# A change to a kernel

A Trainium2 kernel in Tile for eight cores. Each change is traced through the code before it is run; then its result is given, and at the end why.

## The inputs

From the reference program:

~~~python
kernel_name = 'mk_early_fusion_d1_tok_img1024_r4_79979d'
~~~

The reference program's inputs, by name, type and shape, before any split over the cores:

~~~text
x: bfloat16 [16, 3, 96, 96]
txt: bfloat16 [16, 77, 256]
L0_tok_W: bfloat16 [768, 256]
L0_tok_b: bfloat16 [256]
L0_tok_cls_token: bfloat16 [1, 1, 256]
L0_tok_pos_embedding: bfloat16 [1, 37, 256]
L0_tok_gamma: bfloat16 [256]
L0_tok_beta: bfloat16 [256]
L0_attn_W_dq: bfloat16 [128, 256]
L0_attn_W_uq: bfloat16 [256, 128]
L0_attn_W_dkv: bfloat16 [128, 256]
L0_attn_W_uk: bfloat16 [256, 128]
L0_attn_W_uv: bfloat16 [256, 128]
L0_attn_W_o: bfloat16 [256, 256]
L0_ffn_w_gate: bfloat16 [1024, 256]
L0_ffn_w_up: bfloat16 [1024, 256]
L0_ffn_w_down: bfloat16 [256, 1024]
~~~

## The kernel

This version passes the check below.

~~~python
from contextlib import ExitStack
import ml_dtypes
import numpy as np
import concourse.bass as bass
import concourse.tile as tile
from concourse import mybir
F32 = mybir.dt.float32
BF = mybir.dt.bfloat16
HF = mybir.dt.float16
ALU = mybir.AluOpType
ACT = mybir.ActivationFunctionType
AX = mybir.AxisListType
T = 114
E = 256
NH = 16
MAGIC = 1536.0
GROUPS = [list(range(8))]
CORE8 = ("core_a", "core_b", "hbm")
def input_shard_spec():
    return {
        "x": (CORE8, None, None, None),
        "txt": (CORE8, None, None),
        "L0_ffn_w_gate": (CORE8, None),
        "L0_ffn_w_up": (CORE8, None),
        "L0_ffn_w_down": (None, CORE8),
    }
NC_ = 128 + 5 * T
def _positions():
    p0 = np.arange(T)
    p0[:100] = np.arange(100) + 1
    p0[100] = 0
    p1 = p0.copy()
    p1[:64] = np.arange(64) + 37
    p1[64:100] = np.arange(36) + 1
    return p0, p1
def _consts():
    c = np.zeros((128, NC_), np.float32)
    c[:, :128] = np.eye(128)
    for b, pos in enumerate(_positions()):
        ok = pos[None, :] <= pos[:, None]
        m = np.where(ok, 0.0, -1e30)
        o = 128 + T + 2 * T * b
        c[:T, o : o + T] = m
        c[:T, o + T : o + 2 * T] = m.T
    o = 128
    for i in range(36):
        for r in (i, 64 + i):
            c[i + 1, o + r] = 1
            c[37, o + r] = 1
    c[0, o + 100] = 1
    c[38, o + 100] = 1
    return c.astype(ml_dtypes.bfloat16)
def kernel(tc, ins, outs):
    nc = tc.nc
    out = outs[0]
    W = ins["L0_tok_W"]
    cst_dram = nc.inline_tensor(_consts(), name="cst")
    ET = mybir.EngineType
    with (
        ExitStack() as stack,
        tc.sbuf_pool(name="sb", bufs=1) as sb,
        tc.psum_pool(name="pa", bufs=1) as pa,
        tc.psum_pool(name="pb", bufs=2) as pb,
    ):
        S = [pa.tile([128, 512], F32, name="S%d" % i) for i in range(4)]
        def psq(name):
            return pb.tile([128, 512], F32, name=name, tag="q")
        def psg(name):
            return pb.tile([128, 512], F32, name=name, tag="g")
        def st_(shape, dt, name):
            return sb.tile(shape, dt, name=name)
        def mm(out, lhsT, rhs, start=True, stop=True):
            nc.tensor.matmul(out, lhsT, rhs, start=start, stop=stop, skip_group_check=True)
        manual = stack.enter_context(ExitStack())
        manual.enter_context(tc.manual_schedule(engines={ET.PE, ET.Activation, ET.DVE, ET.Pool}))
        warm = st_([128, 512], BF, "warm")
        nc.vector.memset(warm[:], 0.0)
        xr = st_([72, 768], BF, "xr")
        nc.sync.dma_start(out=xr[:], in_=ins["x"].rearrange("b c (r p) w -> (b c r) (p w)", p=8))
        cst = st_([128, NC_], BF, "cst")
        nc.scalar.dma_start(out=cst[:, 0 : 128 + T], in_=cst_dram[:, 0 : 128 + T])
        wt = st_([128, 6, E], BF, "wt")
        nc.sync.dma_start(out=wt[:], in_=W.rearrange("(n q) e -> q n e", q=128))
        pbc = st_([39, E], BF, "pbc")
        nc.scalar.dma_start(out=pbc[0:37, :], in_=ins["L0_tok_pos_embedding"][0, :, :])
        nc.gpsimd.dma_start(out=pbc[37:38, :], in_=ins["L0_tok_b"][:].unsqueeze(0))
        nc.gpsimd.dma_start(out=pbc[38:39, :], in_=ins["L0_tok_cls_token"][0, :, :])
        gam = st_([T, E], BF, "gam")
        nc.gpsimd.dma_start(out=gam[:], in_=ins["L0_tok_gamma"][:].partition_broadcast(T))
        tx = st_([T, 2, E], BF, "tx")
        beta = ins["L0_tok_beta"][:]
        txt = ins["txt"]
        fw = st_([128, 3, E], BF, "fw")
        nc.gpsimd.dma_start(out=tx[0:36, 0, :], in_=beta.partition_broadcast(36))
        nc.gpsimd.dma_start(out=fw[:, 0, :], in_=ins["L0_ffn_w_gate"][:, :])
        nc.gpsimd.dma_start(out=tx[100:101, :, :], in_=beta.partition_broadcast(2).unsqueeze(0))
        nc.gpsimd.dma_start(out=tx[64:100, 1, :], in_=beta.partition_broadcast(36))
        nc.gpsimd.dma_start(out=fw[:, 1, :], in_=ins["L0_ffn_w_up"][:, :])
        nc.gpsimd.dma_start(
            out=fw[:, 2, :].rearrange("p (a i) -> p a i", a=2),
            in_=ins["L0_ffn_w_down"].rearrange("(a p) i -> p a i", p=128),
        )
        wuq = st_([128, 2, 128], BF, "wuq")
        nc.sync.dma_start(out=wuq[:], in_=ins["L0_attn_W_uq"].rearrange("(a p) l -> p a l", p=128))
        wdq = st_([128, E], BF, "wdq")
        nc.sync.dma_start(out=wdq[:], in_=ins["L0_attn_W_dq"][:, :])
        nc.scalar.dma_start(out=tx[36:100, 0, :], in_=txt[0, 0:64, :])
        nc.scalar.dma_start(out=tx[0:64, 1, :], in_=txt[1, 0:64, :])
        nc.sync.dma_start(out=tx[101:T, :, :], in_=txt[:, 64:77, :].rearrange("b t e -> t b e"))
        wuk = st_([128, 2, 128], BF, "wuk")
        nc.sync.dma_start(out=wuk[:], in_=ins["L0_attn_W_uk"].rearrange("(a p) l -> p a l", p=128))
        wdkv = st_([128, E], BF, "wdkv")
        nc.sync.dma_start(out=wdkv[:], in_=ins["L0_attn_W_dkv"][:, :])
        wo = st_([128, 2, E], BF, "wo")
        nc.sync.dma_start(out=wo[:], in_=ins["L0_attn_W_o"].rearrange("(a p) j -> p a j", p=128))
        nc.sync.dma_start(out=cst[:, 128 + T :], in_=cst_dram[:, 128 + T :])
        wuv = st_([128, 2, 128], BF, "wuv")
        nc.gpsimd.dma_start(out=wuv[:], in_=ins["L0_attn_W_uv"].rearrange("(a p) l -> p a l", p=128))
        nc.scalar.preload_act_table_set("natural_log_exp_and_others")
        ident = cst[:, 0:128]
        sel = cst[0:39, 128 : 128 + T]
        o = 128 + T
        maskq = [cst[0:T, o + 2 * T * b : o + 2 * T * b + T] for b in range(2)]
        maskt = [cst[0:T, o + 2 * T * b + T : o + 2 * T * b + 2 * T] for b in range(2)]
        eps = st_([128, 1], F32, "eps")
        nc.vector.memset(eps[:], 1e-5)
        neghalf = st_([128, 1], F32, "neghalf")
        nc.vector.memset(neghalf[:], -0.5)
        onesf = st_([128, 128], F32, "onesf")
        nc.vector.memset(onesf[:], 1.0)
        mq = st_([128, 2, NH, 32], HF, "mq")
        mk = st_([128, 2, NH, 32], HF, "mk")
        nc.vector.memset(mq[:], 0.0)
        nc.vector.memset(mk[:], 0.0)
        negm = [st_([T, NH, 32], BF, "negm%d" % b) for b in range(2)]
        va = [st_([T, NH, 17], HF, "va%d" % b) for b in range(2)]
        for b in range(2):
            nc.vector.memset(negm[b][:], 0.0)
            nc.vector.memset(va[b][:, :, 16:17], 1.0)
        tall = st_([128, 8, 3], F32, "tall")
        wall = st_([128, 8, 3 * E], BF, "wall")
        oall = [st_([T, 8, E], BF, "oall%d" % b) for b in range(2)]
        cc = stack.enter_context(
            tc.collective(replica_groups=GROUPS, shared_outs=[tall[:], wall[:], oall[0][:], oall[1][:]], sems=4)
        )
        fill = psq("fill")
        def fillers(n, cols=512):
            for _ in range(n):
                mm(fill[:, 0:cols], warm[:, 0:128], warm[:, 0:cols])
        fillers(5)
        xr2 = st_([72, 6, 8, 16], BF, "xr2")
        nc.vector.tensor_copy(out=xr2[:], in_=xr[:].rearrange("q (p v s) -> q v p s", p=8, v=6))
        for v in range(6):
            mm(
                S[v // 3][:, 72 * (v % 3) : 72 * (v % 3) + 72], xr2[:, v].rearrange("q p s -> q (p s)"),
                ident[0:72, 0:72].rearrange("p (r h) -> p h r", h=2),
            )
        fillers(2)
        xT = st_([128, 72, 6], BF, "xT")
        for k in range(2):
            nc.vector.tensor_copy(
                out=xT[:, :, 3 * k : 3 * k + 3], in_=S[k][:, 0:216].rearrange("p (v r) -> p r v", v=3)
            )
        mm(S[2][0:T, 0:E], sel, pbc[:], True, False)
        for n in range(6):
            c, hf = n % 3, n // 3
            for b in range(2):
                r = 36 * hf + 18 * b + 6 * c
                mm(
                    S[2][64 * b : 64 * b + 36, 0:E], xT[:, r : r + 6, :].rearrange("p r v -> p (r v)"),
                    wt[:, 2 * c + hf, :], False, n == 5,
                )
        bsel = st_([T, 2], F32, "bsel")
        for b in range(2):
            nc.vector.tensor_reduce(
                out=bsel[:, b : b + 1], in_=ident[0:T, 64 * b : 64 * b + 36], axis=AX.X, op=ALU.add
            )
        nc.vector.tensor_scalar(
            out=bsel[:], in0=bsel[:], scalar1=ident[0:T, 100:101], scalar2=None, op0=ALU.add
        )
        kone = st_([128, 1], F32, "kone")
        nc.vector.tensor_reduce(
            out=kone[:], in_=ident.rearrange("p (i r) -> p i r", r=32)[:, :, 16:17], axis=AX.XY, op=ALU.add
        )
        identh = st_([128, 128], HF, "identh")
        nc.vector.tensor_copy(out=identh[:], in_=ident)
        part = st_([128, 3], F32, "part")
        def absum(i):
            nc.vector.tensor_reduce(
                out=part[:, i : i + 1], in_=fw[:, i, :], axis=AX.X, op=ALU.add, apply_absolute_value=True
            )
        absum(0)
        def rstd_act(var, name):
            ln = st_([T, 1], F32, name + "l")
            nc.scalar.activation(out=ln[:], in_=var, func=ACT.Ln, bias=eps[0:T, :])
            r = st_([T, 1], F32, name)
            nc.scalar.activation(out=r[:], in_=ln[:], func=ACT.Exp, scale=-0.5)
            return r
        wuqT = st_([128, E], BF, "wuqT")
        pu_ = psg("pu_")
        for a in range(2):
            mm(pu_[:, 128 * a : 128 * a + 128], wuq[:, a, :], ident)
        nc.scalar.copy(out=wuqT[:], in_=pu_[:, 0:E])
        fillers(2)
        pB = psg("pB")
        mqT = st_([128, 2, E], HF, "mqT")
        for jb in range(2):
            mm(pB[:, 256 * jb : 256 * jb + 256], wuqT[:, 128 * jb : 128 * jb + 128], wdq[:])
        pA = psg("pA")
        for cb in range(2):
            mm(pA[:, 256 * cb : 256 * cb + 256], wdq[:, 128 * cb : 128 * cb + 128], wuqT[:])
        fillers(3)
        h = st_([T, 2, E], F32, "h")
        st0 = st_([T, 6], F32, "st0")
        nc.vector.bn_stats(out=st0[:], in_=S[2][0:T, 0:E])
        mv0 = st_([T, 2], F32, "mv0")
        nc.vector.bn_aggr(out=mv0[:], in_=st0[:])
        t0 = st_([T, E], F32, "t0")
        nc.vector.scalar_tensor_tensor(
            out=t0[:], in0=S[2][0:T, 0:E], scalar=mv0[:, 0:1], in1=gam[:], op0=ALU.subtract, op1=ALU.mult
        )
        r0 = rstd_act(mv0[:, 1:2], "r0")
        nc.scalar.copy(out=mqT[:].rearrange("p k e -> p (k e)"), in_=pB[:])
        rb = st_([T, 2], F32, "rb")
        nc.vector.tensor_scalar(out=rb[:], in0=bsel[:], scalar1=r0[:], scalar2=None, op0=ALU.mult)
        x1 = [st_([T, E], HF, "x1%d" % b) for b in range(2)]
        m1 = [st_([T, 2], F32, "m1%d" % b) for b in range(2)]
        s1 = [st_([T, 6], F32, "s1%d" % b) for b in range(2)]
        r1 = [None, None]
        x1T = [st_([128, 2, T], HF, "x1T%d" % b) for b in range(2)]
        def blend(b):
            nc.vector.scalar_tensor_tensor(
                out=h[:, b, :], in0=t0[:], scalar=rb[:, b : b + 1], in1=tx[:, b, :], op0=ALU.mult, op1=ALU.add
            )
        def stats(b):
            nc.vector.bn_stats(out=s1[b][:], in_=h[:, b, :])
            nc.vector.bn_aggr(out=m1[b][:], in_=s1[b][:])
            r1[b] = rstd_act(m1[b][:, 1:2], "r1%d" % b)
        def normed(b):
            nc.vector.tensor_scalar(
                out=x1[b][:], in0=h[:, b, :], scalar1=m1[b][:, 0:1], scalar2=r1[b][:], op0=ALU.subtract, op1=ALU.mult
            )
        def x1t(b):
            px = psg("px%d" % b)
            for a in range(2):
                mm(px[:, a * T : a * T + T], x1[b][:, 128 * a : 128 * a + 128], identh[0:T, 0:T])
            nc.vector.tensor_copy(out=x1T[b][:].rearrange("p a t -> p (a t)"), in_=px[:, 0 : 2 * T])
        keffT = st_([128, E], HF, "keffT")
        for jb in range(2):
            mm(S[3][:, 0:E], wuk[:, jb, :], mqT[:, jb, :], jb == 0, jb == 1)
        fillers(2)
        blend(0)
        nc.scalar.copy(out=keffT[:], in_=S[3][:, 0:E])
        stats(0)
        nc.scalar.mul(out=mq[:, :, :, 0:16], in_=pA[:].rearrange("p (k h d) -> p k h d", k=2, d=16), mul=0.25)
        pD = psg("pD")
        for cb in range(2):
            mm(pD[:, 256 * cb : 256 * cb + 256], wdkv[:, 128 * cb : 128 * cb + 128], keffT[:])
        nc.scalar.copy(out=mk[:, :, :, 0:16], in_=pD[:].rearrange("p (k h d) -> p k h d", k=2, d=16))
        fillers(3)
        normed(0)
        blend(1)
        x1t(0)
        fillers(1)
        stats(1)
        woT = st_([128, 2, E], BF, "woT")
        normed(1)
        absum(1)
        absum(2)
        qT = [st_([128, 4 * T], HF, "qT%d" % b) for b in range(2)]
        q2 = [st_([128, 4 * T], HF, "q2%d" % b) for b in range(2)]
        kT = [st_([128, 4 * T], HF, "kT%d" % b) for b in range(2)]
        pq = [psq("pq%d" % b) for b in range(2)]
        def qk(b):
            pk = psg("pk%d" % b)
            for m, p in ((mk, pk), (mq, pq[b])):
                for c in range(4):
                    for kc in range(2):
                        mm(
                            p[:, c * T : c * T + T], m[:, kc, 4 * c : 4 * c + 4, :].rearrange("p h d -> p (h d)"),
                            x1T[b][:, kc, :], c == 0 and kc == 0, kc == 1,
                        )
            nc.vector.tensor_scalar(
                out=kT[b][:], in0=pk[:, 0 : 4 * T], scalar1=kone[:], scalar2=None, op0=ALU.add
            )
            nc.scalar.copy(out=qT[b][:], in_=pq[b][:, 0 : 4 * T])
        def vv(b):
            pv = psg("pv%d" % b)
            for kc in range(2):
                mm(pv[0:T, 0:E], x1T[b][:, kc, :], mv[:, kc, :], kc == 0, kc == 1)
            nc.scalar.copy(out=va[b][:, :, 0:16], in_=pv[0:T, 0:E].rearrange("p (h d) -> p h d", d=16))
        def mask(i, m):
            mm(S[i][0:T, 0 : 4 * T], ident[0:T, 0:T], m.unsqueeze(1).to_broadcast([T, 4, T]), True, False)
        def scores(ii, lhs, rhs):
            for c in range(4):
                ct = slice(c * T, c * T + T)
                for i in ii:
                    r = slice(32 * i, 32 * i + 32)
                    mm(S[i][0:T, ct], lhs[r, ct], rhs[r, ct], False, c == 3)
        def row_max(b, i):
            nc.vector.tensor_reduce(
                out=negm[b][:].rearrange("p (c i) r -> p c i r", i=4)[:, :, i, 16],
                in_=S[i][0:T, 0 : 4 * T].rearrange("p (c k) -> p c k", c=4),
                axis=AX.X, op=ALU.max, negate=True,
            )
        def sub_max(b):
            for c in range(4):
                mm(
                    pq[b][:, c * T : c * T + T], negm[b][:, 4 * c : 4 * c + 4, :].rearrange("p h r -> p (h r)"),
                    ident[0:T, 0:T], False, True,
                )
            nc.scalar.copy(out=q2[b][:], in_=pq[b][:, 0 : 4 * T])
        ex = [st_([T, 4, 4 * T], BF, "ex%d" % b) for b in range(2)]
        py = [None, None]
        def expo(b, i):
            nc.scalar.activation(out=ex[b][:, i, :], in_=S[i][0:T, 0 : 4 * T], func=ACT.Exp)
        def pvmm(b, ii):
            for i in ii:
                for c in range(4):
                    hh = 4 * c + i
                    mm(py[b][0:T, 17 * hh : 17 * hh + 17], ex[b][:, i, c * T : c * T + T], va[b][:, hh, :])
        qk(0)
        x1t(1)
        for kc in range(2):
            for a in range(2):
                mm(
                    S[0][:, 256 * kc + 128 * a : 256 * kc + 128 * a + 128],
                    wo[:, a, 128 * kc : 128 * kc + 128], ident,
                )
        nc.scalar.copy(out=woT[:].rearrange("p k e -> p (k e)"), in_=S[0][:])
        mm(S[3][:, 0:3], onesf[:], part[:])
        tot = st_([128, 3], F32, "tot")
        nc.scalar.copy(out=tot[:], in_=S[3][:, 0:3])
        inc = cc.remote_dma_broadcast_einops(tall[:], tot[:], remote_sem=cc.sems[0], repeat="R p f -> S p R f")
        cc.wait_inc(cc.sems[0], inc, acquire=[tall[:]])
        wT = st_([128, 3, E], BF, "wT")
        for i in range(3):
            for a in range(2):
                mm(
                    S[1 + i // 2][:, 256 * (i % 2) + 128 * a : 256 * (i % 2) + 128 * a + 128],
                    fw[:, i, 128 * a : 128 * a + 128], ident,
                )
        nc.scalar.copy(out=wT[:, 0:2, :], in_=S[1][:].rearrange("p (i e) -> p i e", i=2))
        nc.scalar.copy(out=wT[:, 2, :], in_=S[2][:, 0:E])
        for i in (3, 0, 1, 2):
            mask(i, maskq[0])
        scores(range(4), qT[0], kT[0])
        row_max(0, 0)
        row_max(0, 1)
        qk(1)
        row_max(0, 2)
        row_max(0, 3)
        veff = st_([128, E], HF, "veff")
        mv = st_([128, 2, E], HF, "mv")
        pF = psg("pF")
        for jb in range(2):
            mm(pF[:, 0:E], wuv[:, jb, :], woT[:, jb, :], jb == 0, jb == 1)
        nc.scalar.copy(out=veff[:], in_=pF[:, 0:E])
        for i in (0, 1):
            mask(i, maskq[1])
        scores((0, 1), qT[1], kT[1])
        row_max(1, 0)
        row_max(1, 1)
        pE = psg("pE")
        for cb in range(2):
            mm(pE[:, 256 * cb : 256 * cb + 256], wdkv[:, 128 * cb : 128 * cb + 128], veff[:])
        nc.scalar.copy(out=mv[:].rearrange("p k e -> p (k e)"), in_=pE[:])
        for i in (2, 3):
            mask(i, maskq[1])
        scores((2, 3), qT[1], kT[1])
        row_max(1, 2)
        row_max(1, 3)
        sub_max(0)
        wmean = st_([128, 3], F32, "wmean")
        nc.vector.tensor_reduce(out=wmean[:], in_=tall[:].rearrange("p r f -> p f r"), axis=AX.X, op=ALU.add)
        nc.vector.tensor_scalar(
            out=wmean[:], in0=wmean[:], scalar1=1.0 / (1024 * 256), scalar2=1e-5, op0=ALU.mult, op1=ALU.max
        )
        thr = st_([128, 2, 3], F32, "thr")
        for k in range(2):
            nc.vector.tensor_scalar(
                out=thr[:, k, :], in0=wmean[:], scalar1=0.5 - k, scalar2=None, op0=ALU.mult
            )
        sgn = st_([128, 2, 3, E], BF, "sgn")
        tern = st_([128, 3, E], BF, "tern")
        for i in range(3):
            for k in range(2):
                nc.vector.tensor_scalar(
                    out=sgn[:, k, i, :], in0=wT[:, i, :], scalar1=thr[:, k, i : i + 1], scalar2=None,
                    op0=(ALU.is_gt, ALU.is_lt)[k],
                )
        nc.vector.tensor_tensor(out=tern[:], in0=sgn[:, 0], in1=sgn[:, 1], op=ALU.subtract)
        inc = cc.remote_dma_broadcast_einops(
            wall[:], tern[:].rearrange("p a o -> p (a o)"), remote_sem=cc.sems[1], repeat="R p f -> S p R f"
        )
        cc.wait_inc(cc.sems[1], inc, acquire=[wall[:]])
        vv(0)
        for p in ((0, 1), (2, 3)):
            for i in p:
                mask(i, maskt[0])
            scores(p, kT[0], q2[0])
            for i in p:
                expo(0, i)
            if p[0] == 0:
                vv(1)
        sub_max(1)
        py[0] = psg("py0")
        pvmm(0, (0, 1))
        for p in ((0, 1), (2, 3)):
            for i in p:
                mask(i, maskt[1])
            scores(p, kT[1], q2[1])
            for i in p:
                expo(1, i)
            if p[0] == 0:
                pvmm(0, (2, 3))
        py[1] = psg("py1")
        nc.scalar.preload_act_table(ACT.Silu)
        fill2 = psq("fill2")
        for _ in range(4):
            mm(fill2[:], warm[:, 0:128], warm[:])
        pvmm(1, range(4))
        h1 = [st_([T, E], F32, "h1%d" % b) for b in range(2)]
        obuf = st_([T, 2, E], BF, "obuf")
        wv = wall[:].rearrange("p r (t f) -> p r t f", t=3)
        xqT = [st_([128, 2, T], BF, "xqT%d" % b) for b in range(2)]
        sg = [st_([T, 3], F32, "sg%d" % b) for b in range(2)]
        sl = [st_([T, 2, 512], F32, "sl%d" % b) for b in range(2)]
        z = [st_([T, 2, 512], F32, "z%d" % b) for b in range(2)]
        zq = [st_([T, 2, 512], HF, "zq%d" % b) for b in range(2)]
        zT = [st_([128, 8, T], BF, "zT%d" % b) for b in range(2)]
        def small(n, name):
            return st_([T, n], F32, name)
        xqs = [None, None]
        pyv, rs, s2, m2, r2, d, am, qs, qr, sx, ama, rc, qz, sz, sd, pzs = ([None, None] for _ in range(16))
        def alloc(b):
            n = "%d" % b
            pyv[b] = py[b][0:T, 0 : 17 * NH].rearrange("p (h d) -> p h d", d=17)
            rs[b] = small(NH, "rs" + n)
            s2[b], m2[b] = small(6, "s2" + n), small(2, "m2" + n)
            for one, w, nm in (
                (r2, 1, "r2"), (am, 1, "am"), (qs, 1, "qs"), (qr, 1, "qr"), (sx, 1, "sx"), (ama, 2, "ama"),
                (rc, 2, "rc"), (qz, 1, "qz"), (sz, 1, "sz"), (sd, 1, "sd"), (d, E, "d"),
            ):
                one[b] = small(w, nm + n)
            xqs[b] = st_([T, E], HF, "xq" + n)
        def head_norm(b):
            nc.vector.reciprocal(out=rs[b][:], in_=pyv[b][:, :, 16])
            nc.vector.tensor_tensor(
                out=h1[b][:].rearrange("p (h d) -> p h d", d=16), in0=pyv[b][:, :, 0:16],
                in1=rs[b][:].unsqueeze(2).to_broadcast([T, NH, 16]), op=ALU.mult,
            )
        def stats2(b):
            nc.vector.tensor_add(out=h1[b][:], in0=h1[b][:], in1=h[:, b, :])
            nc.vector.bn_stats(out=s2[b][:], in_=h1[b][:])
            nc.vector.bn_aggr(out=m2[b][:], in_=s2[b][:])
            nc.gpsimd.tensor_scalar(
                out=r2[b][:], in0=m2[b][:, 1:2], scalar1=1e-5, scalar2=1e-10, op0=ALU.add, op1=ALU.mult
            )
            nc.gpsimd.tensor_tensor(out=r2[b][:], in0=r2[b][:], in1=neghalf[0:T], op=ALU.pow)
            nc.vector.tensor_scalar(
                out=d[b][:], in0=h1[b][:], scalar1=m2[b][:, 0:1], scalar2=None, op0=ALU.subtract
            )
        def amax2(b):
            nc.vector.tensor_reduce(out=am[b][:], in_=d[b][:], axis=AX.X, op=ALU.max, apply_absolute_value=True)
        def quant2(b):
            nc.vector.reciprocal(out=qs[b][:], in_=am[b][:])
            nc.vector.tensor_scalar(
                out=qr[b][:], in0=qs[b][:], scalar1=r2[b][:], scalar2=127.0, op0=ALU.min, op1=ALU.mult
            )
            nc.vector.tensor_scalar(
                out=xqs[b][:], in0=d[b][:], scalar1=qr[b][:], scalar2=MAGIC, op0=ALU.mult, op1=ALU.add
            )
            nc.gpsimd.tensor_scalar(
                out=sx[b][:], in0=am[b][:], scalar1=r2[b][:], scalar2=1.0, op0=ALU.mult, op1=ALU.max
            )
            nc.gpsimd.tensor_scalar(
                out=sg[b][:], in0=wmean[0:T, :], scalar1=sx[b][:], scalar2=1e-5 / 127.0, op0=ALU.mult, op1=ALU.mult
            )
        pxq = [None, None]
        def xq_t(b):
            pxq[b] = psg("pxq%d" % b)
            for a in range(2):
                mm(pxq[b][:, a * T : a * T + T], xqs[b][:, 128 * a : 128 * a + 128], identh[0:T, 0:T])
        def xq_evac(b):
            nc.vector.tensor_scalar(
                out=xqT[b][:].rearrange("p a t -> p (a t)"), in0=pxq[b][:, 0 : 2 * T], scalar1=MAGIC, scalar2=None,
                op0=ALU.subtract,
            )
        def gate_up(b, hf):
            for t in range(2):
                for kc in range(2):
                    mm(
                        S[2 * hf + t][0:T, :], xqT[b][:, kc, :],
                        wv[:, 4 * hf : 4 * hf + 4, t, 128 * kc : 128 * kc + 128], kc == 0, kc == 1,
                    )
            nc.scalar.activation(
                out=sl[b][:, hf, :], in_=S[2 * hf][0:T, :], func=ACT.Silu, scale=sg[b][:, 0:1]
            )
        def zmul(b, hf):
            nc.vector.scalar_tensor_tensor(
                out=z[b][:, hf, :], in0=S[2 * hf + 1][0:T, :], scalar=sg[b][:, 1:2], in1=sl[b][:, hf, :],
                op0=ALU.mult, op1=ALU.mult,
            )
        def zmax(b, hf):
            nc.vector.tensor_reduce(
                out=ama[b][:, hf : hf + 1], in_=z[b][:, hf, :], axis=AX.X, op=ALU.max, apply_absolute_value=True
            )
        def zscale0(b):
            nc.vector.reciprocal(out=rc[b][:, 0:1], in_=ama[b][:, 0:1])
            nc.vector.tensor_scalar(out=rc[b][:, 0:1], in0=rc[b][:, 0:1], scalar1=1e5, scalar2=None, op0=ALU.min)
        def zscale1(b):
            nc.vector.reciprocal(out=rc[b][:, 1:2], in_=ama[b][:, 1:2])
            nc.vector.tensor_scalar(
                out=qz[b][:], in0=rc[b][:, 1:2], scalar1=rc[b][:, 0:1], scalar2=127.0, op0=ALU.min, op1=ALU.mult
            )
            nc.gpsimd.tensor_scalar(
                out=sz[b][:], in0=ama[b][:, 1:2], scalar1=ama[b][:, 0:1], scalar2=1e-5, op0=ALU.max, op1=ALU.max
            )
            nc.gpsimd.tensor_scalar(
                out=sd[b][:], in0=sz[b][:], scalar1=wmean[0:T, 2:3], scalar2=1.0 / 127.0, op0=ALU.mult, op1=ALU.mult
            )
            nc.vector.tensor_scalar(
                out=zq[b][:, 0, :], in0=z[b][:, 0, :], scalar1=qz[b][:], scalar2=MAGIC, op0=ALU.mult, op1=ALU.add
            )
            nc.scalar.activation(
                out=zq[b][:, 1, :], in_=z[b][:, 1, :], func=ACT.Copy, scale=qz[b][:], bias=MAGIC
            )
        def zq_t(b):
            pzs[b] = [psq("pz%d%d" % (b, hf)) for hf in range(2)]
            for hf in range(2):
                for a in range(4):
                    mm(pzs[b][hf][:, a * T : a * T + T], zq[b][:, hf, 128 * a : 128 * a + 128], identh[0:T, 0:T])
        def z_evac(b, hf):
            o = zT[b][:, 4 * hf : 4 * hf + 4, :].rearrange("p a t -> p (a t)")
            i = pzs[b][hf][:, 0 : 4 * T]
            if hf == 0:
                nc.vector.tensor_scalar(out=o, in0=i, scalar1=MAGIC, scalar2=None, op0=ALU.subtract)
            else:
                nc.scalar.activation(out=o, in_=i, func=ACT.Copy, bias=-MAGIC)
        pd = [None, None]
        def down(b):
            pd[b] = psg("pd%d" % b)
            for a in range(8):
                mm(pd[b][0:T, 0:E], zT[b][:, a, :], wv[:, a, 2, :], a == 0, a == 7)
        def result(b):
            nc.vector.scalar_tensor_tensor(
                out=obuf[:, b, :], in0=pd[b][0:T, 0:E], scalar=sd[b][:], in1=h1[b][:], op0=ALU.mult, op1=ALU.add
            )
        def send(b):
            inc = cc.remote_dma_broadcast_einops(
                oall[b][:], obuf[:, b, :], remote_sem=cc.sems[2 + b], repeat="R p f -> S p R f"
            )
            cc.wait_inc(cc.sems[2 + b], inc, acquire=[oall[b][:]])
            oo = out.rearrange("(r b) t e -> b t r e", b=2)[b]
            if b == 0:
                nc.sync.dma_start(out=oo[1:101], in_=oall[b][0:100])
            else:
                nc.sync.dma_start(out=oo[37:101], in_=oall[b][0:64])
                nc.scalar.dma_start(out=oo[1:37], in_=oall[b][64:100])
            nc.sync.dma_start(out=oo[0:1], in_=oall[b][100:101])
            nc.scalar.dma_start(out=oo[101:T], in_=oall[b][101:T])
        def fillers2(n):
            for _ in range(n):
                mm(fill2[:], warm[:, 0:128], warm[:])
        alloc(0)
        alloc(1)
        head_norm(0)
        stats2(0)
        amax2(0)
        quant2(0)
        fillers2(9)
        xq_t(0)
        head_norm(1)
        xq_evac(0)
        fillers2(1)
        gate_up(0, 0)
        gate_up(0, 1)
        stats2(1)
        zmul(0, 0)
        amax2(1)
        zmax(0, 0)
        zscale0(0)
        quant2(1)
        xq_t(1)
        zmul(0, 1)
        xq_evac(1)
        zmax(0, 1)
        zscale1(0)
        gate_up(1, 0)
        zq_t(0)
        z_evac(0, 0)
        z_evac(0, 1)
        gate_up(1, 1)
        zmul(1, 0)
        down(0)
        zmax(1, 0)
        result(0)
        send(0)
        zscale0(1)
        zmul(1, 1)
        zmax(1, 1)
        zscale1(1)
        zq_t(1)
        z_evac(1, 0)
        z_evac(1, 1)
        down(1)
        result(1)
        send(1)
~~~

## The check

Each version is built for the chip and then run in the instruction-level simulator with its race detector on. The run must end, and the outputs must be finite and agree with the reference within bounds. A version can fail by a data race, a semaphore race, a deadlock, NaN or inf, wrong values, a read of memory that it has not written, or a refusal by the build. The simulator fills memory that was never written with NaN and refuses most reads of bytes that still belong to an earlier tile. Tile gives a tile its slot at its first write; tiles of one tag take their slots in the order in which the code first writes them, while other ready work may be reordered; a deadlock over slots is found when the kernel is built.

## Change 1, to the kernel above

~~~diff
--- before.py
+++ after.py
@@ -80,7 +80,9 @@
         cst = st_([128, NC_], BF, "cst")
         nc.scalar.dma_start(out=cst[:, 0 : 128 + T], in_=cst_dram[:, 0 : 128 + T])
         wt = st_([128, 6, E], BF, "wt")
-        nc.sync.dma_start(out=wt[:], in_=W.rearrange("(n q) e -> q n e", q=128))
+        Wv = W.rearrange("(n q) e -> q n e", q=128)
+        nc.sync.dma_start(out=wt[:, 0:3, :], in_=Wv[:, 0:3, :])
+        nc.sync.dma_start(out=wt[:, 3:6, :], in_=Wv[:, 3:6, :])
         pbc = st_([39, E], BF, "pbc")
         nc.scalar.dma_start(out=pbc[0:37, :], in_=ins["L0_tok_pos_embedding"][0, :, :])
         nc.gpsimd.dma_start(out=pbc[37:38, :], in_=ins["L0_tok_b"][:].unsqueeze(0))
@@ -161,15 +163,15 @@
             nc.vector.tensor_copy(
                 out=xT[:, :, 3 * k : 3 * k + 3], in_=S[k][:, 0:216].rearrange("p (v r) -> p r v", v=3)
             )
-        mm(S[2][0:T, 0:E], sel, pbc[:], True, False)
         for n in range(6):
-            c, hf = n % 3, n // 3
+            c, hf = n // 2, n % 2
             for b in range(2):
                 r = 36 * hf + 18 * b + 6 * c
                 mm(
                     S[2][64 * b : 64 * b + 36, 0:E], xT[:, r : r + 6, :].rearrange("p r v -> p (r v)"),
-                    wt[:, 2 * c + hf, :], False, n == 5,
+                    wt[:, n, :], n == 0, False,
                 )
+        mm(S[2][0:T, 0:E], sel, pbc[:], False, True)
         bsel = st_([T, 2], F32, "bsel")
         for b in range(2):
             nc.vector.tensor_reduce(
@@ -177,6 +179,9 @@
             )
         nc.vector.tensor_scalar(
             out=bsel[:], in0=bsel[:], scalar1=ident[0:T, 100:101], scalar2=None, op0=ALU.add
+        )
+        nc.vector.tensor_scalar(
+            out=bsel[:], in0=bsel[:], scalar1=1e4, scalar2=1e4, op0=ALU.mult, op1=ALU.subtract
         )
         kone = st_([128, 1], F32, "kone")
         nc.vector.tensor_reduce(
@@ -219,10 +224,14 @@
         nc.vector.scalar_tensor_tensor(
             out=t0[:], in0=S[2][0:T, 0:E], scalar=mv0[:, 0:1], in1=gam[:], op0=ALU.subtract, op1=ALU.mult
         )
-        r0 = rstd_act(mv0[:, 1:2], "r0")
+        rb = st_([T, 2], F32, "rb")
+        ln0 = st_([T, 1], F32, "ln0")
+        nc.scalar.activation(out=ln0[:], in_=mv0[:, 1:2], func=ACT.Ln, bias=eps[0:T, :])
+        for b in range(2):
+            nc.scalar.activation(
+                out=rb[:, b : b + 1], in_=ln0[:], func=ACT.Exp, scale=-0.5, bias=bsel[:, b : b + 1]
+            )
         nc.scalar.copy(out=mqT[:].rearrange("p k e -> p (k e)"), in_=pB[:])
-        rb = st_([T, 2], F32, "rb")
-        nc.vector.tensor_scalar(out=rb[:], in0=bsel[:], scalar1=r0[:], scalar2=None, op0=ALU.mult)
         x1 = [st_([T, E], HF, "x1%d" % b) for b in range(2)]
         m1 = [st_([T, 2], F32, "m1%d" % b) for b in range(2)]
         s1 = [st_([T, 6], F32, "s1%d" % b) for b in range(2)]
@@ -253,20 +262,38 @@
         nc.scalar.copy(out=keffT[:], in_=S[3][:, 0:E])
         stats(0)
         nc.scalar.mul(out=mq[:, :, :, 0:16], in_=pA[:].rearrange("p (k h d) -> p k h d", k=2, d=16), mul=0.25)
+        absum(1)
+        absum(2)
+        woT = st_([128, 2, E], BF, "woT")
+        for kc in range(2):
+            for a in range(2):
+                mm(
+                    S[0][:, 256 * kc + 128 * a : 256 * kc + 128 * a + 128],
+                    wo[:, a, 128 * kc : 128 * kc + 128], ident,
+                )
         pD = psg("pD")
         for cb in range(2):
             mm(pD[:, 256 * cb : 256 * cb + 256], wdkv[:, 128 * cb : 128 * cb + 128], keffT[:])
+        wT = st_([128, 3, E], BF, "wT")
+        for i in range(3):
+            for a in range(2):
+                mm(
+                    S[1 + i // 2][:, 256 * (i % 2) + 128 * a : 256 * (i % 2) + 128 * a + 128],
+                    fw[:, i, 128 * a : 128 * a + 128], ident,
+                )
+        mm(S[3][:, 0:3], onesf[:], part[:])
+        tot = st_([128, 3], F32, "tot")
+        nc.scalar.copy(out=tot[:], in_=S[3][:, 0:3])
+        inc = cc.remote_dma_broadcast_einops(tall[:], tot[:], remote_sem=cc.sems[0], repeat="R p f -> S p R f")
+        cc.wait_inc(cc.sems[0], inc, acquire=[tall[:]])
         nc.scalar.copy(out=mk[:, :, :, 0:16], in_=pD[:].rearrange("p (k h d) -> p k h d", k=2, d=16))
-        fillers(3)
+        nc.scalar.copy(out=woT[:].rearrange("p k e -> p (k e)"), in_=S[0][:])
         normed(0)
         blend(1)
         x1t(0)
         fillers(1)
         stats(1)
-        woT = st_([128, 2, E], BF, "woT")
-        normed(1)
-        absum(1)
-        absum(2)
+        nc.scalar.copy(out=wT[:, 0:2, :], in_=S[1][:].rearrange("p (i e) -> p i e", i=2))
         qT = [st_([128, 4 * T], HF, "qT%d" % b) for b in range(2)]
         q2 = [st_([128, 4 * T], HF, "q2%d" % b) for b in range(2)]
         kT = [st_([128, 4 * T], HF, "kT%d" % b) for b in range(2)]
@@ -320,36 +347,44 @@
                     hh = 4 * c + i
                     mm(py[b][0:T, 17 * hh : 17 * hh + 17], ex[b][:, i, c * T : c * T + T], va[b][:, hh, :])
         qk(0)
-        x1t(1)
-        for kc in range(2):
-            for a in range(2):
-                mm(
-                    S[0][:, 256 * kc + 128 * a : 256 * kc + 128 * a + 128],
-                    wo[:, a, 128 * kc : 128 * kc + 128], ident,
-                )
-        nc.scalar.copy(out=woT[:].rearrange("p k e -> p (k e)"), in_=S[0][:])
-        mm(S[3][:, 0:3], onesf[:], part[:])
-        tot = st_([128, 3], F32, "tot")
-        nc.scalar.copy(out=tot[:], in_=S[3][:, 0:3])
-        inc = cc.remote_dma_broadcast_einops(tall[:], tot[:], remote_sem=cc.sems[0], repeat="R p f -> S p R f")
-        cc.wait_inc(cc.sems[0], inc, acquire=[tall[:]])
-        wT = st_([128, 3, E], BF, "wT")
-        for i in range(3):
-            for a in range(2):
-                mm(
-                    S[1 + i // 2][:, 256 * (i % 2) + 128 * a : 256 * (i % 2) + 128 * a + 128],
-                    fw[:, i, 128 * a : 128 * a + 128], ident,
-                )
-        nc.scalar.copy(out=wT[:, 0:2, :], in_=S[1][:].rearrange("p (i e) -> p i e", i=2))
+        normed(1)
         nc.scalar.copy(out=wT[:, 2, :], in_=S[2][:, 0:E])
         for i in (3, 0, 1, 2):
             mask(i, maskq[0])
+        x1t(1)
         scores(range(4), qT[0], kT[0])
+        wmean = st_([128, 3], F32, "wmean")
+        nc.vector.tensor_reduce(out=wmean[:], in_=tall[:].rearrange("p r f -> p f r"), axis=AX.X, op=ALU.add)
+        nc.vector.tensor_scalar(
+            out=wmean[:], in0=wmean[:], scalar1=1.0 / (1024 * 256), scalar2=1e-5, op0=ALU.mult, op1=ALU.max
+        )
+        thr = st_([128, 2, 3], F32, "thr")
+        for k in range(2):
+            nc.vector.tensor_scalar(
+                out=thr[:, k, :], in0=wmean[:], scalar1=0.5 - k, scalar2=None, op0=ALU.mult
+            )
+        sgn = st_([128, 2, 3, E], BF, "sgn")
+        tern = st_([128, 3, E], BF, "tern")
+        def signs(eng, i):
+            for k in range(2):
+                eng.tensor_scalar(
+                    out=sgn[:, k, i, :], in0=wT[:, i, :], scalar1=thr[:, k, i : i + 1], scalar2=None,
+                    op0=(ALU.is_gt, ALU.is_lt)[k],
+                )
+        for i in (2, 1):
+            signs(nc.gpsimd, i)
+            nc.gpsimd.tensor_tensor(out=tern[:, i, :], in0=sgn[:, 0, i, :], in1=sgn[:, 1, i, :], op=ALU.subtract)
         row_max(0, 0)
         row_max(0, 1)
         qk(1)
         row_max(0, 2)
         row_max(0, 3)
+        signs(nc.vector, 0)
+        nc.vector.tensor_tensor(out=tern[:, 0, :], in0=sgn[:, 0, 0, :], in1=sgn[:, 1, 0, :], op=ALU.subtract)
+        inc = cc.remote_dma_broadcast_einops(
+            wall[:], tern[:].rearrange("p a o -> p (a o)"), remote_sem=cc.sems[1], repeat="R p f -> S p R f"
+        )
+        cc.wait_inc(cc.sems[1], inc, acquire=[wall[:]])
         veff = st_([128, E], HF, "veff")
         mv = st_([128, 2, E], HF, "mv")
         pF = psg("pF")
@@ -371,29 +406,6 @@
         row_max(1, 2)
         row_max(1, 3)
         sub_max(0)
-        wmean = st_([128, 3], F32, "wmean")
-        nc.vector.tensor_reduce(out=wmean[:], in_=tall[:].rearrange("p r f -> p f r"), axis=AX.X, op=ALU.add)
-        nc.vector.tensor_scalar(
-            out=wmean[:], in0=wmean[:], scalar1=1.0 / (1024 * 256), scalar2=1e-5, op0=ALU.mult, op1=ALU.max
-        )
-        thr = st_([128, 2, 3], F32, "thr")
-        for k in range(2):
-            nc.vector.tensor_scalar(
-                out=thr[:, k, :], in0=wmean[:], scalar1=0.5 - k, scalar2=None, op0=ALU.mult
-            )
-        sgn = st_([128, 2, 3, E], BF, "sgn")
-        tern = st_([128, 3, E], BF, "tern")
-        for i in range(3):
-            for k in range(2):
-                nc.vector.tensor_scalar(
-                    out=sgn[:, k, i, :], in0=wT[:, i, :], scalar1=thr[:, k, i : i + 1], scalar2=None,
-                    op0=(ALU.is_gt, ALU.is_lt)[k],
-                )
-        nc.vector.tensor_tensor(out=tern[:], in0=sgn[:, 0], in1=sgn[:, 1], op=ALU.subtract)
-        inc = cc.remote_dma_broadcast_einops(
-            wall[:], tern[:].rearrange("p a o -> p (a o)"), remote_sem=cc.sems[1], repeat="R p f -> S p R f"
-        )
-        cc.wait_inc(cc.sems[1], inc, acquire=[wall[:]])
         vv(0)
         for p in ((0, 1), (2, 3)):
             for i in p:
@@ -569,7 +581,7 @@
         stats2(0)
         amax2(0)
         quant2(0)
-        fillers2(9)
+        fillers2(3)
         xq_t(0)
         head_norm(1)
         xq_evac(0)
@@ -595,12 +607,12 @@
         zmul(1, 0)
         down(0)
         zmax(1, 0)
-        result(0)
-        send(0)
         zscale0(1)
         zmul(1, 1)
         zmax(1, 1)
         zscale1(1)
+        result(0)
+        send(0)
         zq_t(1)
         z_evac(1, 0)
         z_evac(1, 1)
~~~

### Trace

1. The hunks, in order.
 - `wt` is loaded by two sync DMAs, `wt[:, 0:3, :]` and `wt[:, 3:6, :]`.
 - Patch embedding in `S[2]` cols 0:256: the `sel`/`pbc` matmul moves from first (start) to last (no start). The patch matmuls start at `n == 0`, and their order becomes `c, hf = n // 2, n % 2`.
 - `bsel` gets `*1e4 - 1e4`.
 - `r0` and the multiply go; `rb` now comes from `ln0` and two Exp activations biased by `bsel`.
 - The `woT` and `wT` transposes, `absum(1)`, `absum(2)`, the `part` total and the `tall` broadcast (`cc.sems[0]`) move before `normed(0)`; they use `S[0..3]`.
 - `normed(1)` moves after `qk(0)`, and `x1t(1)` after the masks of sample 0.
 - `wmean`, `thr`, `sgn`, `tern` and the `wall` broadcast (`cc.sems[1]`) move earlier; rows 2 and 1 are computed on Pool, row 0 on DVE.
 - `fillers2(9)` becomes 3; `result(0)`/`send(0)` move after `zscale1(1)`.

2. `wt` indices. The old index is `2 * c + hf`. With `c = n // 2, hf = n % 2`, n=0 gives (0,0) and index 0, n=3 gives (1,1) and 3, n=5 gives (2,1) and 5. So `wt[:, n, :]` is the same weight, and `r = 36*hf + 18*b + 6*c` follows the same pair. The halves 0:3 and 3:6 cover all six slabs. This closes.

3. `S[2]` accumulation: does every row that is later read hold a defined sum?
 - The readers are `nc.vector.bn_stats(out=st0[:], in_=S[2][0:T, 0:E])` and the `t0` instruction, both on rows 0..113.
 - Earlier writers: the x transposes use `S[v // 3]`, v 0..5, so only `S[0]` and `S[1]`. Fillers write `fill`; `pu_`, `pB`, `pA` are tag g. `pa` has bufs=1 and each S tile has its own name. So nothing printed writes `S[2]` before this hunk.
 - n=0, b=0: output `S[2][0:36, 0:256]`, start True, M=36. The zero region is ceil(36/32)*32 = 64 partitions, 0..63; their bits are cleared and data is kept. Rows 0..35 get data.
 - n=0, b=1: output rows 64..99, start True. Partitions 64..127 are cleared; rows 64..99 get data.
 - n=1..5 add to the same rows.
 - Last: `mm(S[2][0:T, 0:E], sel, pbc[:], False, True)` writes rows 0..113 with no start.

4. What are the bits on rows 36..63 and 100..113 at that last matmul? The Trainium skill (PSUM) states that a matmul write sets the bit for the whole 32-partition quadrant at each output column, including inactive partitions of a written quadrant, whose data stays untouched; a later matmul without start into them accumulates onto stale data. The write of rows 0..35 reaches quadrants 0..31 and 32..63, so rows 36..63 have set bits over cols 0:256. The write of rows 64..99 reaches 64..95 and 96..127, so rows 100..113 do too.
 - The last matmul therefore adds on rows 36..63 and 100..113. The stale content there is memory never written, filled with NaN.
 - Under a per-element reading of the bits those rows would be clear and overwritten, giving the intended zeros and CLS sum. The PSUM page reports that reading as contradicted by measurement on trn2.
 - In the old order the start matmul covered rows 0..113 first, so every row had data before an accumulate.

5. Does a bad row reach an output? Row 100 is the CLS row: `bsel` is 0 there, and `h` takes `t0 * rb + tx`. Rows 36..63 of sample 0 hold text: `rb` there should be 0, but `mv0` from NaN gives NaN through Ln and Exp, and NaN in `t0` times any value is NaN. So `h[36:64, 0, :]` and `h[100, :, :]` become NaN; `x1`, the scores and `oall` follow. This is NaN on the way and in the output.

6. `bsel`/`rb` arithmetic. A selected row has 1*1e4 - 1e4 = 0, so Exp(-0.5 ln(var+eps)) is the rstd. An unselected row has bias -1e4, so Exp gives 0. The bias is a `[T,1]` F32 pointer, legal. `bsel` is written on DVE before `rb` on ACT. This closes for finite variance.

7. Transposes into `S[0..3]`. `S[0]` was last read by the `xT` copy; `S[1]` likewise; `S[2]` by `t0`, which precedes `blend(0)`. `S[3]` is read by the `keffT` copy before the `part` matmul starts there. Each is a dependence that Tile tracks on the same tile. `part` columns 0, 1 and 2 are all written by `absum` calls ahead of `mm(S[3][:, 0:3], onesf[:], part[:])`. `woT` is evacuated before `mask(0, ...)`, and both `wT` copies precede `for i in (3, 0, 1, 2)`.

8. Can the manual order on PE, ACT and DVE form a cycle? PE at the `part` matmul waits for DVE `absum(2)`, which follows `stats(0)`; that needs `rb` from ACT, already issued before the `mqT` copy. ACT `tot` waits for PE, then copies `mk` and `woT`. `normed(0)` waits for `r1[0]`, issued on ACT before `tot`. PE `x1t(1)` waits for `normed(1)`, which follows `kT[0]` and needs `r1[1]`, issued on ACT before `qT[0]`. Each wait points back in program order. No cycle.

9. Tag g order up to `pE` is `pu_, pB, pA, pD, px0, pk0, px1, pk1, pF, pE`; each tile's reader is issued before the reuse two tiles later. Tag q: `fill` is last used at `fillers(1)`, ahead of `pq0` and `pq1`. These close.

10. Pool signs. Operands are SBUF: `wT` BF, `thr` F32 `[128,1]`, `sgn`, `tern`. No PSUM is touched. `wT` 1 and 2 are written on ACT and `thr` on DVE before them. `tern` rows 2 and 1 (Pool) and 0 (DVE) are disjoint and all precede the `wall` broadcast. Does Pool accept `is_gt`? The Trainium skill does not say; no printed line refuses it.

11. Remote transfers. `tall` and `wall` keep `cc.sems[0]` and `cc.sems[1]` with one send and one wait each; every send comes before its wait in program order, and neither send depends on a later result of a peer. `wmean` is defined ahead of `quant2`. This closes.

12. Tail. `result(0)` now follows `zscale1(1)` on DVE; that needs `gate_up(1, 1)`, which PE issues before `down(0)`. `pd0` is read before `pd1`'s slot matters, as tag g has two. `send(0)` still precedes `send(1)`.

13. Weighing. The only fault that survives is the `S[2]` ordering of steps 3 to 5, and it does not depend on the schedule: rows 36..63 and 100..113 receive a non-start accumulate onto memory never written, under bits set per quadrant. The doubt is whether the simulator follows quadrant bits or element bits; with element bits the version would pass. A flagged unwritten read is a second possible label. The forecast is NaN.

Verdict before the run: it produces NaN or inf (chance of passing: 38 in 100).

### Result

The version read memory that it had not written, or went out of bounds.

~~~text
concourse.bass_interp.WorkerFailure: Worker process crashed during simulation: 1 (exit code 1), 2 (exit code 1), 3 (exit code 1), 4 (exit code 1), 5 (exit code 1), 6 (exit code 1), 7 (exit code 1), 8 (exit code 1)
Worker 1 raised RuntimeError: Attempt to read data for psum tensor S2_105 (id: 3) accessed memory that's partially uninitialized
(The other workers' errors are in this exception's `raised`, and on stderr.)
~~~

## Trying a fix

Steps 3 and 4 found it: the message's psum tensor `S2_105` is `S[2]`, where the two `n == 0` starts leave rows 36..63 and 100..113 without data before the final non-start `sel` matmul. One zero start over `0:T` supplies it and keeps `pbc` last.

~~~diff
--- before.py
+++ after.py
@@ -164,4 +164,5 @@
                 out=xT[:, :, 3 * k : 3 * k + 3], in_=S[k][:, 0:216].rearrange("p (v r) -> p r v", v=3)
             )
+        mm(S[2][0:T, 0:E], warm[:, 0:T], warm[:, 0:E], True, False)
         for n in range(6):
             c, hf = n // 2, n % 2
@@ -170,5 +171,5 @@
                 mm(
                     S[2][64 * b : 64 * b + 36, 0:E], xT[:, r : r + 6, :].rearrange("p r v -> p (r v)"),
-                    wt[:, n, :], n == 0, False,
+                    wt[:, n, :], False, False,
                 )
         mm(S[2][0:T, 0:E], sel, pbc[:], False, True)
~~~

`warm` is all zero, so the new start writes defined zeros on all 114 rows and 256 columns, and every later matmul adds to them. The sum equals the old one up to order, and no tile or space is added. The remaining risk is a fault hidden so far: the Pool comparisons, the biased Exp, or the moved broadcasts. The trace found none, so a pass is likely. Chance of passing: 87 in 100.

The patched version passed the check.

The patched version passed, so the zero start supplies the missing data in `S[2]` and the check met no second fault; it was not run on a chip. The patch cures the fault and keeps the `sel` matmul last, so `pbc` is still needed only after the patch matmuls. It adds one matmul on PE. The other hunks passed only together, so none is proven alone. The code shows no other place to mend.

## Why change 1 failed

The deciding rule is on the PSUM page of the Trainium skill: on trn2 a matmul write sets the has-written bits of whole 32-partition quadrants at its output columns, while inactive partitions keep their old data. A later matmul without start adds onto that data. Before the change, the full-height `sel` matmul came first with start and gave rows 0..113 their data.

A chip would be harmed too, by the same rule: stale PSUM is added silently. Row 100, the CLS row, has `bsel` 0 and keeps that sum. The other affected rows get `rb` 0, so finite stale values vanish there. Not run on a chip.

The trace in hindsight. The cause was reached, but the predicted symptom was wrong: the run refused the read instead of carrying NaN. Steps 3 and 4 decided it, and they hold. Step 5 is false in "This is NaN on the way and in the output": the simulator stopped at the read, so no output was produced. Step 13 left open whether bits go by quadrant or element and whether an unwritten read is flagged; the refusal settles the second and supports quadrant bits. Step 10 left Pool's `is_gt` open; the patched version keeps those lines, so the check accepts them.

To carry over. When a full-height matmul that starts a PSUM accumulation is moved behind partial-height ones, round each partial output up to whole 32-partition quadrants. Every row inside them that the later accumulate covers must already hold data that belongs to this sum, at every column where the bits are set. A quadrant that no partial output reaches keeps the bits that earlier work left, unless a start covers it.
